# Stage A, last block: spare activation buffers for the residual's later chunks, with all token loads issued early

A Trainium2 kernel in raw Bass, reviewed for correctness before it was run.

## The reference

~~~python
import numpy as np
import jax
import jax.numpy as jnp
def _softmax(x, axis=-1):
    return jax.nn.softmax(x, axis=axis)
def _gelu(x):
    return jax.nn.gelu(x, approximate=True)
def _silu(x):
    return jax.nn.silu(x)
def _sigmoid(x):
    return jax.nn.sigmoid(x)
def _layernorm(x, axis=-1, eps=1e-05):
    m = jnp.mean(x, axis=axis, keepdims=True)
    v = jnp.var(x, axis=axis, keepdims=True)
    return (x - m) / jnp.sqrt(v + eps)
def _scatter_add(tgt, idx, src, axis=0):
    return tgt.at[idx].add(src)
def _segment_sum(src, seg, n):
    return jax.ops.segment_sum(src, seg, n)
kernel_name = 'mk_seq_postln_d1_jaxref_r4_87d275'
def setup_inputs(seed: int=0):
    np.random.seed(seed)
    _w = jnp.asarray
    def _L0_attn_setup():
        import jax, jax.numpy as jnp
        import numpy as np
        D_MODEL = 512
        D_STATE = 64
        D_CONV = 4
        EXPAND = 2
        D_HEAD = 128
        NGROUPS = 1
        CHUNK = 64
        D_INNER = EXPAND * D_MODEL
        NHEADS = D_INNER // D_HEAD
        CONV_DIM = D_INNER + 2 * NGROUPS * D_STATE
        D_IN_PROJ = 2 * D_INNER + 2 * NGROUPS * D_STATE + NHEADS
        BATCH, SEQLEN = (2, 1024)
        EPS = 1e-05
        def _segsum_exp(dA):
            L = dA.shape[-1]
            cum = jnp.cumsum(dA, axis=-1)
            seg = cum[..., :, None] - cum[..., None, :]
            mask = jnp.tril(jnp.ones((L, L), bool))
            return jnp.where(mask, jnp.exp(jnp.where(mask, seg, 0.0)), 0.0)
        def _ssd(x, dt, A, Bm, Cm, D):
            b, l, h, p = x.shape
            g, n = (Bm.shape[2], Bm.shape[3])
            nc = l // CHUNK
            hpg = h // g
            xr = x.reshape(b, nc, CHUNK, h, p)
            dtr = dt.reshape(b, nc, CHUNK, h)
            Bh = jnp.repeat(Bm.reshape(b, nc, CHUNK, g, n), hpg, axis=3)
            Ch = jnp.repeat(Cm.reshape(b, nc, CHUNK, g, n), hpg, axis=3)
            dA = jnp.moveaxis(dtr * A, -1, -2)
            xdt = xr * dtr[..., None]
            Lmat = _segsum_exp(dA)
            Y_diag = jnp.einsum('bcshn,bczhn,bchsz,bczhp->bcshp', Ch, Bh, Lmat, xdt)
            cum = jnp.cumsum(dA, axis=-1)
            decay_states = jnp.exp(cum[..., -1:] - cum)
            states = jnp.einsum('bczhn,bchz,bczhp->bchpn', Bh, decay_states, xdt)
            chunk_decay = jnp.exp(cum[..., -1])
            def step(carry, inp):
                s, dec = inp
                return (carry * dec[..., None, None] + s, carry)
            init = jnp.zeros((b, h, p, n), x.dtype)
            _, prev_states = jax.lax.scan(step, init, (jnp.moveaxis(states, 1, 0), jnp.moveaxis(chunk_decay, 1, 0)))
            prev_states = jnp.moveaxis(prev_states, 0, 1)
            Y_off = jnp.einsum('bcshn,bchpn,bchs->bcshp', Ch, prev_states, jnp.exp(cum))
            y = (Y_diag + Y_off).reshape(b, l, h, p)
            return y + x * D[None, None, :, None]
        def _forward(u, W_in, conv_w, conv_b, dt_bias, A_log, D, norm_w, W_out):
            b, l, _ = u.shape
            zxbcdt = jnp.einsum('bld,ed->ble', u, W_in)
            z = zxbcdt[..., :D_INNER]
            xBC = zxbcdt[..., D_INNER:D_INNER + CONV_DIM]
            dt = jax.nn.softplus(zxbcdt[..., -NHEADS:] + dt_bias)
            xp = jnp.pad(xBC, ((0, 0), (D_CONV - 1, 0), (0, 0)))
            xconv = conv_b
            for k in range(D_CONV):
                xconv = xconv + xp[:, k:k + l, :] * conv_w[:, k]
            xBC = jax.nn.silu(xconv)
            x = xBC[..., :D_INNER].reshape(b, l, NHEADS, D_HEAD)
            Bm = xBC[..., D_INNER:D_INNER + NGROUPS * D_STATE].reshape(b, l, NGROUPS, D_STATE)
            Cm = xBC[..., D_INNER + NGROUPS * D_STATE:].reshape(b, l, NGROUPS, D_STATE)
            A = -jnp.exp(A_log)
            y = _ssd(x, dt, A, Bm, Cm, D).reshape(b, l, D_INNER)
            yg = y * jax.nn.silu(z)
            var = jnp.mean(yg * yg, axis=-1, keepdims=True)
            yn = yg * jax.lax.rsqrt(var + EPS) * norm_w
            return jnp.einsum('ble,de->bld', yn, W_out)
        key = jax.random.key(seed)
        ks = jax.random.split(key, 8)
        u = jax.random.normal(ks[0], (BATCH, SEQLEN, D_MODEL), jnp.float32)
        W_in = jax.random.normal(ks[1], (D_IN_PROJ, D_MODEL), jnp.float32) * D_MODEL ** (-0.5)
        conv_w = jax.random.normal(ks[2], (CONV_DIM, D_CONV), jnp.float32) * 0.2
        conv_b = jnp.zeros((CONV_DIM,), jnp.float32)
        dt = jnp.exp(jax.random.uniform(ks[3], (NHEADS,)) * (np.log(0.1) - np.log(0.001)) + np.log(0.001))
        dt_bias = dt + jnp.log(-jnp.expm1(-dt))
        A_log = jnp.log(jax.random.uniform(ks[4], (NHEADS,), minval=1.0, maxval=16.0))
        D = jnp.ones((NHEADS,), jnp.float32)
        norm_w = jnp.ones((D_INNER,), jnp.float32)
        W_out = jax.random.normal(ks[5], (D_MODEL, D_INNER), jnp.float32) * D_INNER ** (-0.5)
        return dict(u=u, W_in=W_in, conv_w=conv_w, conv_b=conv_b, dt_bias=dt_bias, A_log=A_log, D=D, norm_w=norm_w, W_out=W_out)
    _L0_attn_in = _L0_attn_setup()
    def _L0_ffn_setup():
        import jax, jax.numpy as jnp
        import numpy as np
        D_MODEL = 512
        D_EXPERT = 2048
        EPS = 1e-08
        def ternary_quant(w):
            scale = jnp.mean(jnp.abs(w)) + EPS
            q = jnp.clip(jnp.round(w / scale), -1.0, 1.0) * scale
            return w + jax.lax.stop_gradient(q - w)
        key = jax.random.key(seed)
        k_x, k_up, k_gate, k_down = jax.random.split(key, 4)
        std_in = 1.0 / np.sqrt(D_MODEL)
        std_exp = 1.0 / np.sqrt(D_EXPERT)
        return {'x': jax.random.normal(k_x, (4, 512, D_MODEL), dtype=jnp.float32), 'W_up': jax.random.normal(k_up, (D_EXPERT, D_MODEL), dtype=jnp.float32) * std_in, 'W_gate': jax.random.normal(k_gate, (D_EXPERT, D_MODEL), dtype=jnp.float32) * std_in, 'W_down': jax.random.normal(k_down, (D_MODEL, D_EXPERT), dtype=jnp.float32) * std_exp}
    _L0_ffn_in = _L0_ffn_setup()
    _d = {'L0_attn_u': _L0_attn_in['u'], 'L0_attn_W_in': _L0_attn_in['W_in'], 'L0_attn_conv_w': _L0_attn_in['conv_w'], 'L0_attn_conv_b': _L0_attn_in['conv_b'], 'L0_attn_dt_bias': _L0_attn_in['dt_bias'], 'L0_attn_A_log': _L0_attn_in['A_log'], 'L0_attn_D': _L0_attn_in['D'], 'L0_attn_norm_w': _L0_attn_in['norm_w'], 'L0_attn_W_out': _L0_attn_in['W_out'], 'L0_ffn_W_up': _L0_ffn_in['W_up'], 'L0_ffn_W_gate': _L0_ffn_in['W_gate'], 'L0_ffn_W_down': _L0_ffn_in['W_down']}
    _x0 = _d['L0_attn_u']
    _d['L0_attn_u'] = jax.random.normal(jax.random.fold_in(jax.random.key(seed), 1), (2, 2048, 512), dtype=_x0.dtype)
    del _x0
    return _d
def reference(L0_attn_u, L0_attn_W_in, L0_attn_conv_w, L0_attn_conv_b, L0_attn_dt_bias, L0_attn_A_log, L0_attn_D, L0_attn_norm_w, L0_attn_W_out, L0_ffn_W_up, L0_ffn_W_gate, L0_ffn_W_down):
    def _L0_attn_ref(u, W_in, conv_w, conv_b, dt_bias, A_log, D, norm_w, W_out):
        import jax, jax.numpy as jnp
        import numpy as np
        D_MODEL = 512
        D_STATE = 64
        D_CONV = 4
        EXPAND = 2
        D_HEAD = 128
        NGROUPS = 1
        CHUNK = 64
        D_INNER = EXPAND * D_MODEL
        NHEADS = D_INNER // D_HEAD
        CONV_DIM = D_INNER + 2 * NGROUPS * D_STATE
        D_IN_PROJ = 2 * D_INNER + 2 * NGROUPS * D_STATE + NHEADS
        BATCH, SEQLEN = (2, 1024)
        EPS = 1e-05
        def _segsum_exp(dA):
            L = dA.shape[-1]
            cum = jnp.cumsum(dA, axis=-1)
            seg = cum[..., :, None] - cum[..., None, :]
            mask = jnp.tril(jnp.ones((L, L), bool))
            return jnp.where(mask, jnp.exp(jnp.where(mask, seg, 0.0)), 0.0)
        def _ssd(x, dt, A, Bm, Cm, D):
            b, l, h, p = x.shape
            g, n = (Bm.shape[2], Bm.shape[3])
            nc = l // CHUNK
            hpg = h // g
            xr = x.reshape(b, nc, CHUNK, h, p)
            dtr = dt.reshape(b, nc, CHUNK, h)
            Bh = jnp.repeat(Bm.reshape(b, nc, CHUNK, g, n), hpg, axis=3)
            Ch = jnp.repeat(Cm.reshape(b, nc, CHUNK, g, n), hpg, axis=3)
            dA = jnp.moveaxis(dtr * A, -1, -2)
            xdt = xr * dtr[..., None]
            Lmat = _segsum_exp(dA)
            Y_diag = jnp.einsum('bcshn,bczhn,bchsz,bczhp->bcshp', Ch, Bh, Lmat, xdt)
            cum = jnp.cumsum(dA, axis=-1)
            decay_states = jnp.exp(cum[..., -1:] - cum)
            states = jnp.einsum('bczhn,bchz,bczhp->bchpn', Bh, decay_states, xdt)
            chunk_decay = jnp.exp(cum[..., -1])
            def step(carry, inp):
                s, dec = inp
                return (carry * dec[..., None, None] + s, carry)
            init = jnp.zeros((b, h, p, n), x.dtype)
            _, prev_states = jax.lax.scan(step, init, (jnp.moveaxis(states, 1, 0), jnp.moveaxis(chunk_decay, 1, 0)))
            prev_states = jnp.moveaxis(prev_states, 0, 1)
            Y_off = jnp.einsum('bcshn,bchpn,bchs->bcshp', Ch, prev_states, jnp.exp(cum))
            y = (Y_diag + Y_off).reshape(b, l, h, p)
            return y + x * D[None, None, :, None]
        def _forward(u, W_in, conv_w, conv_b, dt_bias, A_log, D, norm_w, W_out):
            b, l, _ = u.shape
            zxbcdt = jnp.einsum('bld,ed->ble', u, W_in)
            z = zxbcdt[..., :D_INNER]
            xBC = zxbcdt[..., D_INNER:D_INNER + CONV_DIM]
            dt = jax.nn.softplus(zxbcdt[..., -NHEADS:] + dt_bias)
            xp = jnp.pad(xBC, ((0, 0), (D_CONV - 1, 0), (0, 0)))
            xconv = conv_b
            for k in range(D_CONV):
                xconv = xconv + xp[:, k:k + l, :] * conv_w[:, k]
            xBC = jax.nn.silu(xconv)
            x = xBC[..., :D_INNER].reshape(b, l, NHEADS, D_HEAD)
            Bm = xBC[..., D_INNER:D_INNER + NGROUPS * D_STATE].reshape(b, l, NGROUPS, D_STATE)
            Cm = xBC[..., D_INNER + NGROUPS * D_STATE:].reshape(b, l, NGROUPS, D_STATE)
            A = -jnp.exp(A_log)
            y = _ssd(x, dt, A, Bm, Cm, D).reshape(b, l, D_INNER)
            yg = y * jax.nn.silu(z)
            var = jnp.mean(yg * yg, axis=-1, keepdims=True)
            yn = yg * jax.lax.rsqrt(var + EPS) * norm_w
            return jnp.einsum('ble,de->bld', yn, W_out)
        return _forward(u, W_in, conv_w, conv_b, dt_bias, A_log, D, norm_w, W_out)
    def _L0_ffn_ref(x, W_up, W_gate, W_down):
        import jax, jax.numpy as jnp
        import numpy as np
        D_MODEL = 512
        D_EXPERT = 2048
        EPS = 1e-08
        def ternary_quant(w):
            scale = jnp.mean(jnp.abs(w)) + EPS
            q = jnp.clip(jnp.round(w / scale), -1.0, 1.0) * scale
            return w + jax.lax.stop_gradient(q - w)
        wu = ternary_quant(W_up)
        wg = ternary_quant(W_gate)
        wd = ternary_quant(W_down)
        up = jnp.einsum('bsd,ed->bse', x, wu)
        gate = jnp.einsum('bsd,ed->bse', x, wg)
        hidden = jax.nn.silu(up) * gate
        return jnp.einsum('bse,de->bsd', hidden, wd)
    x = L0_attn_u
    x = _layernorm(x + _L0_attn_ref(x, L0_attn_W_in, L0_attn_conv_w, L0_attn_conv_b, L0_attn_dt_bias, L0_attn_A_log, L0_attn_D, L0_attn_norm_w, L0_attn_W_out), axis=-1)
    x = _layernorm(x + _L0_ffn_ref(x, L0_ffn_W_up, L0_ffn_W_gate, L0_ffn_W_down), axis=-1)
    return x
_drawn_inputs = setup_inputs
def setup_inputs(seed=0):
    import zlib
    import numpy as np
    out = dict(_drawn_inputs(seed))
    spreads = {'L0_attn_conv_b': (0.0, 0.1), 'L0_attn_D': (1.0, 0.2), 'L0_attn_norm_w': (1.0, 0.2)}
    factors = {}
    for name, (base, spread) in spreads.items():
        noise = np.random.default_rng([zlib.crc32(name.encode()), seed]).standard_normal(out[name].shape)
        drawn = base * np.exp(spread * noise) if base else spread * noise
        out[name] = jnp.asarray(drawn.astype(out[name].dtype))
    for name, factor in factors.items():
        out[name] = (out[name] * factor).astype(out[name].dtype)
    return out
~~~

## The kernel before

This version passed the check below.

Parts that the change does not touch are left out, as marked.

~~~python
from contextlib import ExitStack
import concourse.bass as bass
from concourse import mybir
F32 = mybir.dt.float32
F16 = mybir.dt.float16
ALU = mybir.AluOpType
ACT = mybir.ActivationFunctionType
AX = mybir.AxisListType
P = 128
D = 512
NB = 8
T = 512
C = T // P
H = 8
N = 64
KD = D // P
QC = H + 1
KF = 16
COL_CB = 2 * H * P
COL_DT = COL_CB + 2 * N
WCOL = COL_DT + H
FW = KF * D
QW = FW // NB // 2
SU = 16.0
SW = 64.0
SY = 64.0
SX = 64.0
INV = 1.0 / (SU * SW)
XS = SY / (2.0 * SU * SW)
EPS = 1e-5
EPS_Q = 1e-8
ULP = 2.0 ** -23
BIG = 3
TILES = 2 * H + 1
SLOTS = 10
CB_AT = 7
DT_V = 9
PIECES = [(COL_CB, 2 * N + H)] + [(c0, 512) for c0 in range(0, COL_CB, 512)]
N_IN, N_ABS = len(PIECES), 12
def wait(eng, sem, value):
    if isinstance(value, int) and value <= 0:
        return
    eng.wait_ge(sem, value)
def wait_apart(eng, sem, value, passed):
    wait(eng, sem, value)
    if not isinstance(value, int):
# ... lines 47 to 74 left out
def build(nc, a, out):
    with ExitStack() as ctx:
        keep = {
            "cum_dram": nc.dram_tensor("cum_dram", [2, C, H, P], F32, kind="Internal").ap(),
            "tern_dram": nc.dram_tensor("tern_dram", [3, NB, P, 2 * QW], F16, kind="Internal").ap(),
            "x1_dram": nc.dram_tensor("x1_dram", [NB, C, P, D], F32, kind="Internal").ap(),
            "weights": ctx.enter_context(nc.sbuf_tensor("weights", [P, 2 * KD * WCOL], F16)),
            "ident": ctx.enter_context(nc.sbuf_tensor("ident", [P, P], F32)),
            "ffn_scale": ctx.enter_context(nc.sbuf_tensor("ffn_scale", [P, 3], F32)),
            "exponent": ctx.enter_context(nc.sbuf_tensor("exponent", [P, C], F32)),
            "raw": ctx.enter_context(nc.sbuf_tensor("raw", [P, 2, 2048], F32)),
            "xin_in": ctx.enter_context(nc.semaphore("xin_in")),
            "tern_in": [ctx.enter_context(nc.semaphore(f"tern_in{w}")) for w in range(3)],
        }
        keep["passed"] = {e: ctx.enter_context(nc.semaphore(f"passed_{e}")) for e in ("sp", "pe", "pool", "dve")}
        stage_a(nc, a, keep)
        stage_b(nc, keep, out)
def stage_a(nc, a, keep):
# ... lines 93 to 95 left out
    with ExitStack() as ctx:
        def sb(name, shape, dt=F32):
            return ctx.enter_context(nc.sbuf_tensor(name, shape, dt))
        def sem(name):
            return ctx.enter_context(nc.semaphore(name))
        def bank(name):
            return ctx.enter_context(nc.psum_tensor(name, [P, 512], F32))
# ... lines 103 to 120 left out
        xdt = wide[:, 0, 2 * T:4 * T].rearrange("p (b c t) -> p b c t", b=2, c=C)
        u_tok = wide[:, 1, 0:2 * D].rearrange("p (b d) -> p b d", b=2)
        res = wide[:, 1, 2 * D:4 * D].rearrange("p (b d) -> p b d", b=2)
        raw = keep["raw"]
        y_hi, y_lo = (raw[:, k, :].bitcast(F16).rearrange("p (h t) -> p h t", h=H) for k in range(2))
# ... lines 126 to 139 left out
        last_lo = conv_buf[:, 0:H * T // 2].bitcast(F16).rearrange("p (h t) -> p h t", h=H)
        th = sb("th", [P, 2, T])
        thz = sb("thz", [P, 2, T])
        halo = sb("halo", [P, 2, QC, 3])
        x_ch = sb("x_ch", [P, H, T])
# ... lines 145 to 165 left out
        cum_t = sb("cum_t", [C * H, P])
        stats = sb("stats", [P, 2, 6])
        mv = sb("mv", [P, 2, 2])
        var_e = sb("var_e", [P, 2])
        rstd = sb("rstd", [P, 2])
        ms = sb("ms", [P, C])
        rms = sb("rms", [P, C])
        ring = [bank(f"ring{k}") for k in range(BIG)]
        p_turn, p_st, p_y, p_misc, p_ssq = (bank(x) for x in ("p_turn", "p_st", "p_y", "p_misc", "p_ssq"))
        consts_in = sem("consts_in")
# ... lines 176 to 178 left out
        u_in = sem("u_in")
        utok_in = [sem(f"utok_in{k}") for k in range(2)]
        cumt_out = sem("cumt_out")
        cumb_in = [sem(f"cumb_in{h}") for h in range(H)]
        x1_out = [sem(f"x1_out{k}") for k in range(2)]
        tern_out = [sem(f"tern_out{k}") for k in range(2)]
        made = sem("made")
# ... lines 186 to 199 left out
        big_full = sem("big_full")
        big_free = [sem(f"big_free{k}") for k in range(BIG)]
        halo_ok = sem("halo_ok")
        tap_ok = sem("tap_ok")
        th_ok = sem("th_ok")
        silu_ok = sem("silu_ok")
        thz_ok = sem("thz_ok")
        misc_full = sem("misc_full")
        misc_free = sem("misc_free")
        dt_v = sem("dt_v")
        dt_a = sem("dt_a")
        cum_ok = sem("cum_ok")
        dec_ok = sem("dec_ok")
        turn_full = sem("turn_full")
        turn_free = sem("turn_free")
        seg_ok = sem("seg_ok")
        e_ok = sem("e_ok")
        grow_ok = sem("grow_ok")
        cdec_ok = sem("cdec_ok")
        bdec_ok = sem("bdec_ok")
        st0_ok = sem("st0_ok")
        m_ok = sem("m_ok")
        st_full = sem("st_full")
        st_ok = sem("st_ok")
        y_full = sem("y_full")
        y_ok = sem("y_ok")
        yg_ok = sem("yg_ok")
        yhi_ok = sem("yhi_ok")
        ylo_ok = sem("ylo_ok")
        sq_ok = sem("sq_ok")
        sqsum_ok = sem("sqsum_ok")
        ssq_full = sem("ssq_full")
        ms_ok = sem("ms_ok")
        rms_ok = sem("rms_ok")
        stat_ok = sem("stat_ok")
        mv_ok = sem("mv_ok")
        var_ok = sem("var_ok")
        rstd_ok = sem("rstd_ok")
        x1_ok = sem("x1_ok")
        def raw_piece(m):
            w = PIECES[m][1]
            return raw[:, m % 2, 0:KD * w].rearrange("p (k e) -> p k e", k=KD)
        def gated_parts(n):
            return (last_hi, last_lo) if is_at(n, NB - 1) else (y_hi, y_lo)
        def late_chunk(t, s):
            return s // 2 if is_at(t, NB - 1) and s % 2 == 1 and 0 < s < 2 * C else None
        def raw_arrived(m):
            return raw_in[m % 2], 16 * (m // 2 + 1)
        def abs_buffer(i):
            return wide[:, i % 4, :] if i % 4 < 2 else raw[:, i % 4 - 2, :]
        def run_steps(eng, step):
            step(0, 0)
            with eng.Fori(0, (NB - 2) // 2) as i:
                step(i * 2 + 1, 1)
                step(i * 2 + 2, 0)
            step(NB - 1, 1)
            step(NB, 0)
        block = ctx.enter_context(nc.Block())
        @block.sync
        def _(sp):
            def load_raw(m):
                if m >= 2:
                    sp.wait_ge(w_hi_ok, m - 1)
                    sp.wait_ge(w_lo_ok, m - 1)
                c0, w = PIECES[m]
                sp.dma_start(raw_piece(m), a["w_in"][:, :, c0:c0 + w]).then_inc(raw_in[m % 2], 16)
            def load_abs(i):
                if i >= 4:
                    k, count = abs_engine(i - 4)
                    sp.wait_ge(abs_ok[k], count)
                elif i >= 2:
                    sp.wait_ge(w_lo_ok, N_IN)
                    sp.wait_ge(w_hi_ok, N_IN)
                sp.dma_start(abs_buffer(i).rearrange("p (n q) -> p n q", n=2),
                             a["w_ffn"][i // 4, 2 * (i % 4):2 * (i % 4) + 2].rearrange("n p q -> p n q")).then_inc(abs_in[i % 4], 16)
            def store_cum(n, par):
                wait_apart(sp, misc_free, n * 3 + 2, passed["sp"])
                sp.dma_start(cum_dram[par].rearrange("c h p -> (c h) p"), cum_t[:, :]).then_inc(cumt_out, 16)
                sp.wait_ge(cumt_out, n * 16 + 16)
            def load_cum(n, par, h):
                wait_apart(sp, seg_ok, n * H + (h + 1 - H), passed["sp"])
                wait_apart(sp, grow_ok, n * H + (h + 1 - H), passed["sp"])
                src = cum_dram[par, :, h, :].rearrange("(o c) p -> o c p", o=1).broadcast_to([P, C, P])
                sp.dma_start(cum_b[:, h, :, :], src).then_inc(cumb_in[h], 16)
            def store_x1(n, c):
                wait_apart(sp, x1_ok, n * C + (c + 1), passed["sp"])
                sp.dma_start(x1_dram[n, c], res[:, c % 2, :]).then_inc(x1_out[c % 2], 16)
            def load_utok(n, c):
                wait_apart(sp, stat_ok, n * C + (c - 1), passed["sp"])
                sp.dma_start(u_tok[:, c % 2, :], a["u_tok"][n, c]).then_inc(utok_in[c % 2], 16)
            load_raw(0)
            sp.dma_start(u_raw, a["u_t"][0]).then_inc(u_in, 16)
            load_raw(1)
            for dst, src in ((conv_w[:, :, :], a["conv_w"]), (conv_b[:, :], a["conv_b"]), (norm_w[:, :], a["norm_w"])):
                sp.dma_start(dst, src).then_inc(consts_in, 16)
            for dst, src in ((dt_bias, a["dt_bias"]), (a_log, a["a_log"]), (d_skip, a["d_skip"])):
                sp.dma_start(dst[:, :], src.rearrange("(o h) -> o h", o=1).broadcast_to([P, H])).then_inc(consts_in, 16)
            load_raw(2)
            load_abs(0)
            load_raw(3)
            load_abs(1)
            load_raw(4)
            sp.dma_start(cum_b[:, :, :, :].rearrange("p h c t -> p (h c t)"), a["w_out"]).then_inc(wout_in, 16)
            for i in range(2, N_ABS):
                load_abs(i)
            store_cum(0, 0)
            sp.wait_ge(wout_ok, 3)
            for h in range(H):
                load_cum(0, 0, h)
            k, count = abs_engine(N_ABS - 3)
            sp.wait_ge(abs_ok[k], count)
            def step(t, par):
                for s in range(SLOTS):
                    if s == 0 and not (is_at(t, NB) or is_at(t, NB - 1)):
                        wait_apart(sp, silu_ok, t * 10 + 10, passed["sp"])
                        sp.dma_start(u_raw, a["u_t"][t + 1]).then_inc(u_in, 16)
                    late = late_chunk(t, s - 1)
                    if late is not None:
                        if late < 2:
                            load_utok(t - 1, late + 2)
                        store_x1(t - 1, late)
                    if s == 0 and not (is_at(t, 0) or is_at(t, NB - 1)):
                        load_utok(t - 1, 2)
                        load_utok(t - 1, 3)
                        store_x1(t - 1, 0)
                        store_x1(t - 1, 1)
                    if s == 1 and not (is_at(t, 0) or is_at(t, NB - 1)):
                        store_x1(t - 1, 2)
                        store_x1(t - 1, 3)
                    if is_at(t, NB):
                        continue
                    if s == (8 if is_at(t, NB - 1) else 2):
                        load_utok(t, 0)
                        load_utok(t, 1)
                    if s <= 5:
                        wait_apart(sp, tern_ok, t * 6 + (s - 1), passed["sp"])
                        sp.dma_start(raw_q[:, s % 2, :],
                                     a["w_ffn"][s // 2, t, :, (s % 2) * QW:(s % 2 + 1) * QW]).then_inc(rawq_in[s % 2], 16)
                    if 3 <= s <= 8:
                        k = s - 3
                        wait_apart(sp, tern_ok, t * 6 + (k + 1), passed["sp"])
                        sp.dma_start(tern_dram[k // 2, t, :, (k % 2) * QW:(k % 2 + 1) * QW],
                                     tern[:, k % 2, :]).then_inc(tern_out[k % 2], 16)
                    if is_at(t, NB - 1):
                        if s == 9:
                            sp.wait_ge(big_full, chunk_count(NB - 2, C - 1))
                            sp.dma_start(raw[:, 0, :].rearrange("p (c d) -> p c d", c=C),
                                         x1_dram[0].rearrange("c p d -> p c d")).then_inc(keep["xin_in"], 16)
                            sp.wait_ge(big_full, tile_count(NB - 1, TILES - 1))
                            for k in range(2):
                                sp.wait_ge(tern_out[k], 16 * NB * 3)
                            for w in range(2):
                                sp.dma_start(weights[:, w * FW:(w + 1) * FW].rearrange("p (n q) -> p n q", n=NB),
                                             tern_dram[w].rearrange("n p q -> p n q")).then_inc(keep["tern_in"][w], 16)
                        continue
                    if s == 7:
                        store_cum(t + 1, 1 - par)
                        for h in range(7):
                            load_cum(t + 1, 1 - par, h)
                    if s == 8:
                        load_cum(t + 1, 1 - par, 7)
            run_steps(sp, step)
            for k in range(2):
                sp.wait_ge(x1_out[k], 16 * NB * C // 2)
                sp.wait_ge(tern_out[k], 16 * NB * 3)
        @block.tensor
        def _(pe):
            def dt_proj(n):
                pe.wait_ge(u_lo_ok, n + 1)
                if is_at(n, 0):
                    pe.wait_ge(w_lo_ok, 1)
# ... lines 371 to 388 left out
            def tile(n, j):
                b, used = tile_bank(n, j)
                wait(pe, big_free[b], used)
                col = tile_column(j)
                if is_at(n, 0) and col % 512 == 0 and col < COL_CB:
                    pe.wait_ge(w_lo_ok, col // 512 + 2)
                i = 0
                for k in range(KD):
                    for us, ws in ((u_hi, 0), (u_lo, 0), (u_hi, 1)):
                        mm = pe.matmul(ring[b][:, :], w_in[:, ws, k, col:col + P], us[:, k * T:(k + 1) * T],
                                       start=(i == 0), stop=(i == 3 * KD - 1))
                        i += 1
                mm.then_inc(big_full, 1)
            def chunk_out(n, c, heads=range(H)):
                b, used = chunk_bank(n, c)
                if 0 in heads:
                    pe.wait_ge(big_free[b], used)
                if c == 0:
                    if is_at(n, 0):
                        pe.wait_ge(wout_ok, 3)
                hi, lo = gated_parts(n)
                for h in heads:
                    if c == 0 and (h == 0 or h >= H - 2):
                        pe.wait_ge(ylo_ok, n * H + max(h + 1, H - 2))
                    for ys, ws in ((hi, 0), (hi, 1), (lo, 0)):
                        mm = pe.matmul(ring[b][:, :], ys[:, h, c * P:(c + 1) * P], w_out[:, ws, h, :],
                                       start=(h == 0 and ys is hi and ws == 0),
                                       stop=(h == H - 1 and ys is lo))
                if H - 1 in heads:
                    mm.then_inc(big_full, 1)
            def cb(t):
                pe.wait_ge(silu_ok, silu_count(t, CB_AT))
                pe.wait_ge(misc_free, t * 3 + 2)
                for c in range(C):
# ... lines 423 to 425 left out
            def turn_b(t):
                wait_apart(pe, turn_free, t * 9, passed["pe"])
                for c in range(C):
                    mm = pe.transpose(p_turn[:, c * N:(c + 1) * N], b_ch[:, c * P:(c + 1) * P], ident[0:N, 0:N])
                mm.then_inc(turn_full, 1)
            def turn_x(t, h):
                pe.wait_ge(turn_free, t * 9 + (h + 1))
                if h == 1:
                    pe.wait_ge(silu_ok, silu_count(t, QC - 1))
                for c in range(C):
                    mm = pe.transpose(p_turn[:, c * P:(c + 1) * P], x_ch[:, h, c * P:(c + 1) * P], ident[:, :])
# ... lines 437 to 469 left out
            def step(t, par):
                for s in range(SLOTS):
                    if is_at(t, NB - 1):
                        if s < 2 * C:
                            chunk_out(t - 1, s // 2, range(0, H // 2) if s % 2 == 0 else range(H // 2, H))
                    elif s <= 1 and not is_at(t, 0):
                        chunk_out(t - 1, 2 * s)
# ... lines 477 to 509 left out
        def _(act):
# ... lines 511 to 525 left out
            def conv_in(n, par, i):
# ... lines 527 to 532 left out
                wait(act, tap_ok, v * 3 - 3)
                wait(act, silu_ok, silu_count(n, i - 2))
                act.activation(pre[:, buf, 3:3 + T], ring[b][:, :], ACT.Copy, scale=INV)
                act.activation(acc[:, buf, :], ring[b][:, :], ACT.Identity, bias=tap_bias[:, q:q + 1],
                               scale=tap3[:, q:q + 1]).then_inc(big_free[b], 1)
            def conv_tanh(n, par, i):
                v = n * QC + i
                buf = (par + i) % 2
                act.wait_ge(tap_ok, v * 3 + 3)
                act.activation(th[:, buf, :], acc[:, buf, :], ACT.Tanh,
                               scale=1.0 if i == CB_AT else 1.0 / XS).then_inc(th_ok, 1)
            def z_tanh(n, h):
                b, _ = tile_bank(n, tile_of_z(h))
                act.wait_ge(big_full, tile_count(n, tile_of_z(h)))
                if h >= 2:
                    b2, used2 = tile_bank(n, tile_of_z(h - 2))
                    act.wait_ge(big_free[b2], used2 + 1)
                act.activation(thz[:, h % 2, :], ring[b][:, :], ACT.Tanh, scale=0.5 * INV).then_inc(thz_ok, 1)
            def dt_exp(n):
                act.wait_ge(dt_v, n * DT_V + 2)
# ... lines 553 to 646 left out
        def _(pool):
# ... lines 648 to 668 left out
            def rms_root(n):
                pool.wait_ge(ms_ok, n + 1)
                pool.tensor_tensor(rms[:, :], ms[:, :], exponent[:, :], ALU.pow).then_inc(rms_ok, 1)
            def norm_root(n, c):
                pool.wait_ge(var_ok, n * C + (c + 1))
# ... lines 674 to 682 left out
            def state0(t, par, h):
                wait_apart(pool, y_full, t * H + (h - 1), passed["pool"])
                pool.tensor_copy(st[0:N, h % 2, 0, :], carry[:, par, h, :]).then_inc(st0_ok, 1)
            def c_decay(t, h):
# ... lines 687 to 694 left out
            def y_low(t, h):
                wait_apart(pool, yhi_ok, t * H + (h + 1), passed["pool"])
                hi, lo = gated_parts(t)
                pool.tensor_tensor(lo[:, h, :], yg[:, :], hi[:, h, :], ALU.subtract).then_inc(ylo_ok, 1)
            def add_squares(t, h):
                pool.wait_ge(sq_ok, t * H + (h + 1))
                wait(pool, sqsum_ok, t * (H - 1) + (h - 1))
                pool.tensor_tensor(sq_sum[:, :], sq_sum[:, :], sq[:, :], ALU.add).then_inc(sqsum_ok, 1)
            def step(t, par):
                for s in range(SLOTS):
# ... lines 705 to 717 left out
                    if is_at(t, NB - 1) and s == 1:
                        rms_root(t - 1)
                    if late_chunk(t, s - 1) is not None:
                        norm_root(t - 1, late_chunk(t, s - 1))
                    if s <= 1 and not (is_at(t, 0) or is_at(t, NB - 1)):
                        norm_root(t - 1, 2 * s)
                        norm_root(t - 1, 2 * s + 1)
            run_steps(pool, step)
        @block.vector
        def _(dve):
# ... lines 728 to 732 left out
            def abs_piece(i):
                if abs_engine(i)[0] != 1:
                    return
                dve.wait_ge(abs_in[i % 4], 16 * (i // 4 + 1))
                dve.tensor_reduce(abs_sum[:, i // 4, i % 4:i % 4 + 1], abs_buffer(i), AX.X, ALU.add,
                                  apply_absolute_value=True).then_inc(abs_ok[1], 1)
            def split_u(n):
# ... lines 740 to 742 left out
            def conv(n, par, i):
# ... lines 744 to 746 left out
                buf = (par + i) % 2
                dve.wait_ge(big_free[b], used + 1)
                dve.tensor_copy(pre[:, buf, 0:3], halo[:, par, q, :]).then_inc(halo_ok, 1)
                dve.wait_ge(halo_ok, v + 1)
                dve.tensor_copy(halo[:, par, q, :], pre[:, buf, T:T + 3])
                for k in range(3):
# ... lines 753 to 755 left out
                    dve.scalar_tensor_tensor(acc[:, buf, :], pre[:, buf, tap:tap + T], taps[:, q, tap:tap + 1],
                                             acc[:, buf, :], ALU.mult, ALU.add).then_inc(tap_ok, 1)
            def silu(n, par, i):
                q = conv_weights(i)
# ... lines 760 to 762 left out
                if q < H:
                    dve.scalar_tensor_tensor(x_ch[:, q, :], th[:, buf, :], 1.0, acc[:, buf, :], ALU.add,
                                             ALU.mult).then_inc(silu_ok, 1)
                    return
                wait(dve, cdec_ok, n * H)
                dve.scalar_tensor_tensor(c_ch[:, :], th[0:N, buf, :], 1.0, acc[0:N, buf, :], ALU.add,
                                         ALU.mult).then_inc(silu_ok, 1)
                dve.scalar_tensor_tensor(b_ch[:, :], th[N:P, buf, :], 1.0, acc[N:P, buf, :], ALU.add,
                                         ALU.mult).then_inc(silu_ok, 1)
            def z_gate(n, h):
                b, used = tile_bank(n, tile_of_z(h))
                dve.wait_ge(thz_ok, n * H + (h + 1))
                wait(dve, yg_ok, n * H + (h + 1 - H))
                dve.scalar_tensor_tensor(z_ch[:, h, :], thz[:, h % 2, :], 1.0, ring[b][:, :], ALU.add,
                                         ALU.mult).then_inc(big_free[b], 1)
            def dt_first(n):
                base = n * DT_V
                dve.wait_ge(misc_full, n * 4 + 1)
                dve.scalar_tensor_tensor(dt_x[:, :, :], p_misc[:, 0:C * H].rearrange("p (c h) -> p c h", c=C), INV,
                                         dt_bias[:, :].unsqueeze(1).broadcast_to([P, C, H]), ALU.mult,
                                         ALU.add).then_inc(dt_v, 1)
                dve.wait_ge(dt_v, base + 1)
                dve.scalar_tensor_tensor(dt_n[:, :, :], dt_x[:, :, :], -1.0, dt_x[:, :, :], ALU.mult,
                                         ALU.min).then_inc(dt_v, 1)
            def dt_second(n):
                base = n * DT_V
                dve.wait_ge(dt_a, n * 2 + 1)
                dve.tensor_scalar(dt_w[:, :, :], dt_e[:, :, :], 1.0, 1.0 + ULP, ALU.add, ALU.max).then_inc(dt_v, 1)
                dve.wait_ge(dt_v, base + 3)
                dve.tensor_scalar(dt_m[:, :, :], dt_w[:, :, :], -1.0, None, ALU.add).then_inc(dt_v, 1)
                dve.wait_ge(dt_v, base + 4)
                dve.reciprocal(dt_r[:, :, :], dt_m[:, :, :]).then_inc(dt_v, 1)
            def dt_third(n, par):
# ... lines 796 to 802 left out
                dve.scalar_tensor_tensor(dts[:, par, :, :], dt_x[:, :, :], 0.0, dt_s[:, :, :], ALU.max,
                                         ALU.add).then_inc(dt_v, 1)
                dve.wait_ge(dt_v, base + 8)
                dve.tensor_tensor(da[:, :, :], dts[:, par, :, :], a_neg[:, :].unsqueeze(1).broadcast_to([P, C, H]),
# ... lines 807 to 822 left out
            def b_read(t):
                dve.wait_ge(turn_full, t * 9 + 1)
                wait(dve, bdec_ok, t * H)
                dve.tensor_copy(b_tok[:, :, :], p_turn[:, 0:C * N].rearrange("p (c n) -> p c n", c=C)).then_inc(turn_free, 1)
            def x_dt(t, par, h):
                dve.wait_ge(turn_full, t * 9 + (h + 2))
                wait(dve, y_full, t * H + (h - 1))
                dve.tensor_tensor(xdt[:, h % 2, :, :], p_turn[:, :].rearrange("p (c e) -> p c e", c=C),
                                  dts[:, par, :, h:h + 1].broadcast_to([P, C, P]), ALU.mult).then_inc(turn_free, 1)
            def within(t, h):
                dve.wait_ge(e_ok, t * H + (h + 1))
                if h == 0:
                    dve.wait_ge(misc_free, t * 3 + 3)
                dve.tensor_tensor(seg[:, h % 2, :, :], seg[:, h % 2, :, :], cb_mask[:, :, :], ALU.mult).then_inc(m_ok, 1)
            def state_update(t, par, h, c):
                if c == 0:
                    dve.wait_ge(st_full, t * H + (h + 1))
                    dve.wait_ge(grow_ok, t * H + (h + 1))
                    dve.wait_ge(st0_ok, t * H + (h + 1))
                else:
                    dve.wait_ge(st_ok, t * 32 + (h * 4 + c))
                dst = st[0:N, h % 2, c + 1, :] if c < C - 1 else carry[:, par, h, :]
                dve.scalar_tensor_tensor(dst, st[0:N, h % 2, c, :], grow[:, h % 2, c, P - 1:P],
                                         p_st[0:N, c * P:(c + 1) * P], ALU.mult, ALU.add).then_inc(st_ok, 1)
            def skip(t, h):
                dve.wait_ge(y_full, t * H + (h + 1))
                wait(dve, yg_ok, t * H + h)
                dve.scalar_tensor_tensor(y_ch[:, :], x_ch[:, h, :], d_skip[:, h:h + 1], p_y[:, :],
                                         ALU.mult, ALU.add).then_inc(y_ok, 1)
            def mean_square(n):
                k = (SY * SW) ** 2
                dve.wait_ge(ssq_full, n + 1)
                dve.tensor_scalar(ms[:, :], p_ssq[:, 0:C], k / (H * P), k * EPS, ALU.mult, ALU.add).then_inc(ms_ok, 1)
            def residual(n, c):
                b, used = chunk_bank(n, c)
                dve.wait_ge(big_full, chunk_count(n, c))
                if c == 0:
                    dve.wait_ge(rms_ok, n + 1)
                dve.wait_ge(utok_in[c % 2], n * 32 + 16 * (c // 2 + 1))
                wait(dve, x1_out[c % 2], n * 32 + 16 * (c // 2))
                dve.scalar_tensor_tensor(res[:, c % 2, :], ring[b][:, :], rms[:, c:c + 1], u_tok[:, c % 2, :],
                                         ALU.mult, ALU.add).then_inc(big_free[b], 1)
                dve.wait_ge(big_free[b], used + 1)
                dve.bn_stats(stats[:, c % 2, :], res[:, c % 2, :]).then_inc(stat_ok, 1)
                wait_apart(dve, stat_ok, n * C + (c + 1), passed["dve"])
                dve.bn_aggr(mv[:, c % 2, :], stats[:, c % 2, :]).then_inc(mv_ok, 1)
                dve.wait_ge(mv_ok, n * C + (c + 1))
                dve.tensor_scalar(var_e[:, c % 2:c % 2 + 1], mv[:, c % 2, 1:2], EPS, None, ALU.add).then_inc(var_ok, 1)
            def normalise(n, c):
                dve.wait_ge(rstd_ok, n * C + (c + 1))
                dve.tensor_scalar(res[:, c % 2, :], res[:, c % 2, :], mv[:, c % 2, 0:1], rstd[:, c % 2:c % 2 + 1],
                                  ALU.subtract, ALU.mult).then_inc(x1_ok, 1)
            def quantise(t, k):
                w, half = k // 2, k % 2
                dve.wait_ge(rawq_in[half], t * 48 + 16 * (k // 2 + 1))
                dve.tensor_scalar(tneg[:, half, :], raw_q[:, half, :], nthr[:, w:w + 1], -1.0, ALU.is_ge,
                                  ALU.add).then_inc(tneg_ok, 1)
                dve.wait_ge(tneg_ok, t * 6 + (k + 1))
                wait(dve, tern_out[half], t * 48 + 16 * (k // 2))
                dve.scalar_tensor_tensor(tern[:, half, :], raw_q[:, half, :], thr[:, w:w + 1], tneg[:, half, :],
                                         ALU.is_gt, ALU.add).then_inc(tern_ok, 1)
            dve.memset(ones[:, :], 1.0)
            dve.memset(halo[:, :, :, :], 0.0)
            w_lo(0)
            split_u(0)
            w_lo(1)
            dve.wait_ge(consts_in, 16 * 6)
            for q, k in ((slice(0, H), 0.5 * XS), (slice(H, QC), 0.5)):
                dve.tensor_scalar(taps[:, q, :], conv_w[:, q, :], k, None, ALU.mult).then_inc(consts_ok, 1)
                dve.tensor_scalar(tap_bias[:, q], conv_b[:, q], k, None, ALU.mult).then_inc(consts_ok, 1)
                dve.tensor_scalar(tap3[:, q], conv_w[:, q, 3], k * INV, None, ALU.mult).then_inc(consts_ok, 1)
            dve.tensor_scalar(norm_s[:, :], norm_w[:, :], SW, None, ALU.mult).then_inc(consts_ok, 1)
            dve.wait_ge(a_exp, 1)
            dve.tensor_scalar(a_neg[:, :], a_pos[:, :], -1.0, None, ALU.mult).then_inc(consts_ok, 1)
            dve.wait_ge(consts_ok, 8)
            dt_first(0)
            dt_second(0)
            dt_third(0, 0)
            w_lo(2)
            done = 0
            for h in range(H):
                if h == CB_AT:
                    conv(0, 0, CB_AT)
                i = h if h < CB_AT else QC - 1
                conv(0, 0, i)
                if h == CB_AT:
                    silu(0, 0, CB_AT)
                if h == 0:
                    cum_read(0, 0)
                    cum_turned(0)
# ... lines 913 to 921 left out
            def ffn_scales():
                for k, count in (abs_engine(N_ABS - 2), abs_engine(N_ABS - 1)):
                    dve.wait_ge(abs_ok[k], count)
                dve.tensor_reduce(abs_col[:, :], abs_sum[:, :, :], AX.X, ALU.add).then_inc(abs_col_ok, 1)
                dve.wait_ge(abs_full, 1)
                dve.tensor_scalar(ffn_scale[:, :], p_ssq[:, 0:3], 1.0 / (FW * P), EPS_Q, ALU.mult, ALU.add).then_inc(scale_ok, 1)
                dve.wait_ge(scale_ok, 1)
                dve.tensor_scalar(thr[:, :], ffn_scale[:, :], 0.5, None, ALU.mult).then_inc(scale_ok, 1)
                dve.tensor_scalar(nthr[:, :], ffn_scale[:, :], -0.5, None, ALU.mult).then_inc(scale_ok, 1)
                dve.wait_ge(scale_ok, 3)
            def step(t, par):
                if is_at(t, NB):
# ... lines 934 to 939 left out
                    return
                more = not is_at(t, NB - 1)
                for s in range(SLOTS):
                    before = s <= 1 and not (is_at(t, 0) or is_at(t, NB - 1))
                    late = late_chunk(t, s)
                    if s == 0:
# ... lines 946 to 980 left out
                    if is_at(t, NB - 1) and s == 1:
                        mean_square(t - 1)
                    if late is not None:
                        residual(t - 1, late)
                    if late_chunk(t, s - 1) is not None:
                        normalise(t - 1, late_chunk(t, s - 1))
                    if is_at(t, 0) and s == 0:
                        abs_piece(N_ABS - 1)
                    if is_at(t, 0) and s == 1:
                        ffn_scales()
                    if s == (1 if is_at(t, 0) else 0) and more:
                        split_u(t + 1)
                    if s >= 2 and more:
# ... lines 994 to 1004 left out
                    if s >= 2 and more:
                        silu(t + 1, 1 - par, s - 2 if s < 9 else QC - 1)
            run_steps(dve, step)
def stage_b(nc, keep, out):
    tern_dram, x1_dram = keep["tern_dram"], keep["x1_dram"]
    weights, ident, ffn_scale, exponent = keep["weights"], keep["ident"], keep["ffn_scale"], keep["exponent"]
    passed = keep["passed"]
    with ExitStack() as ctx:
        def sb(name, shape, dt=F32):
            return ctx.enter_context(nc.sbuf_tensor(name, shape, dt))
        def sem(name):
            return ctx.enter_context(nc.semaphore(name))
        def bank(name):
            return ctx.enter_context(nc.psum_tensor(name, [P, 512], F32))
# ... lines 1019 to 1074 left out
        def _(sp):
            def load_x(n):
                wait_apart(sp, px_full, n * KD, passed["sp"])
                sp.dma_start(x_in[:, :, :], x1_dram[n].rearrange("c p d -> p c d")).then_inc(xin_in, 16)
            def load_res(n, c):
                wait_apart(sp, res_ok, n * C + (c - 1), passed["sp"])
                sp.dma_start(x_res[:, c % 2, :], x1_dram[n, c]).then_inc(xres_in[c % 2], 16)
            def store(n, c):
                wait_apart(sp, y_ok, n * C + (c + 1), passed["sp"])
                sp.dma_start(out[n, c], y[:, c % 2, :]).then_inc(y_out[c % 2], 16)
            load_x(1)
# ... lines 1086 to 1153 left out
        def _(act):
# ... lines 1155 to 1159 left out
            def hidden(n, par, m):
                act.wait_ge(up_full, n * KF + (m + 1))
                wait(act, act_ok, n * KF + (m - 1))
                act.activation(th[:, m % 2, :], p_up[m % 2][:, :], ACT.Tanh, scale=tanh_scale[:, 0:1]).then_inc(th_ok, 1)
                act.wait_ge(hid_ok, n * KF + (m + 1))
                if m == 0:
# ... lines 1166 to 1190 left out
        def _(dve):
# ... lines 1192 to 1207 left out
            def residual(n, c):
                dve.wait_ge(down_full, n * C + (c + 1))
                dve.wait_ge(xres_in[c % 2], n * 32 + 16 * (c // 2 + 1))
                dve.scalar_tensor_tensor(res[:, c % 2, :], p_down[c % 2][:, :], out_scale[:, 0:1], x_res[:, c % 2, :],
                                         ALU.mult, ALU.add).then_inc(res_ok, 1)
                dve.wait_ge(res_ok, n * C + (c + 1))
                dve.bn_stats(stats[:, c % 2, :], res[:, c % 2, :]).then_inc(stat_ok, 1)
                wait_apart(dve, stat_ok, n * C + (c + 1), passed["dve"])
                dve.bn_aggr(mv[:, c % 2, :], stats[:, c % 2, :]).then_inc(mv_ok, 1)
                dve.wait_ge(mv_ok, n * C + (c + 1))
                dve.tensor_scalar(var_e[:, c % 2:c % 2 + 1], mv[:, c % 2, 1:2], EPS, None, ALU.add).then_inc(var_ok, 1)
            def normalise(n, c):
                dve.wait_ge(rstd_ok, n * C + (c + 1))
# ... lines 1221 to 1252 left out
def kernel(L0_attn_u, L0_attn_W_in, L0_attn_conv_w, L0_attn_conv_b, L0_attn_dt_bias, L0_attn_A_log, L0_attn_D,
# ... lines 1254 to 1287 left out
    a = {k[3:]: nc.dram_tensor(k, v.shape, mybir.dt.from_np(v.dtype), kind="ExternalInput").ap() for k, v in arrays.items()}
    out = nc.dram_tensor("out", (NB, C, P, D), F32, kind="ExternalOutput").ap()
# ... lines 1290 to 1294 left out
~~~

## The change

The change shortens the tail of stage A. In the last block the tanh buffers `th` and `thz` are no longer needed, so chunks 2 and 3 use them in place of `u_tok` and `res`. All four token loads of that block can then be issued together in slot 8 of the last main step. Chunks 2 and 3 also no longer wait for the stores of chunks 0 and 1 before they write their results.

~~~diff
--- before.py
+++ after.py
@@ -240,8 +240,12 @@
             w = PIECES[m][1]
             return raw[:, m % 2, 0:KD * w].rearrange("p (k e) -> p k e", k=KD)
         def gated_parts(n):
             return (last_hi, last_lo) if is_at(n, NB - 1) else (y_hi, y_lo)
+        def residual_buffers(n, c):
+            if is_at(n, NB - 1) and c >= 2:
+                return th[:, c % 2, :], thz[:, c % 2, :]
+            return u_tok[:, c % 2, :], res[:, c % 2, :]
         def late_chunk(t, s):
             return s // 2 if is_at(t, NB - 1) and s % 2 == 1 and 0 < s < 2 * C else None
         def raw_arrived(m):
             return raw_in[m % 2], 16 * (m // 2 + 1)
@@ -282,12 +286,15 @@
                 src = cum_dram[par, :, h, :].rearrange("(o c) p -> o c p", o=1).broadcast_to([P, C, P])
                 sp.dma_start(cum_b[:, h, :, :], src).then_inc(cumb_in[h], 16)
             def store_x1(n, c):
                 wait_apart(sp, x1_ok, n * C + (c + 1), passed["sp"])
-                sp.dma_start(x1_dram[n, c], res[:, c % 2, :]).then_inc(x1_out[c % 2], 16)
+                sp.dma_start(x1_dram[n, c], residual_buffers(n, c)[1]).then_inc(x1_out[c % 2], 16)
             def load_utok(n, c):
-                wait_apart(sp, stat_ok, n * C + (c - 1), passed["sp"])
-                sp.dma_start(u_tok[:, c % 2, :], a["u_tok"][n, c]).then_inc(utok_in[c % 2], 16)
+                if is_at(n, NB - 1) and c >= 2:
+                    sp.wait_ge(silu_ok, NB * 10)
+                else:
+                    wait_apart(sp, stat_ok, n * C + (c - 1), passed["sp"])
+                sp.dma_start(residual_buffers(n, c)[0], a["u_tok"][n, c]).then_inc(utok_in[c % 2], 16)
             load_raw(0)
             sp.dma_start(u_raw, a["u_t"][0]).then_inc(u_in, 16)
             load_raw(1)
             for dst, src in ((conv_w[:, :, :], a["conv_w"]), (conv_b[:, :], a["conv_b"]), (norm_w[:, :], a["norm_w"])):
@@ -318,18 +325,22 @@
                         if late < 2:
                             load_utok(t - 1, late + 2)
                         store_x1(t - 1, late)
                     if s == 0 and not (is_at(t, 0) or is_at(t, NB - 1)):
-                        load_utok(t - 1, 2)
-                        load_utok(t - 1, 3)
+                        if not is_at(t, NB):
+                            load_utok(t - 1, 2)
+                            load_utok(t - 1, 3)
                         store_x1(t - 1, 0)
                         store_x1(t - 1, 1)
                     if s == 1 and not (is_at(t, 0) or is_at(t, NB - 1)):
                         store_x1(t - 1, 2)
                         store_x1(t - 1, 3)
                     if is_at(t, NB):
                         continue
-                    if s == (8 if is_at(t, NB - 1) else 2):
+                    if is_at(t, NB - 1) and s == 8:
+                        for c in range(C):
+                            load_utok(t, c)
+                    if s == 2 and not is_at(t, NB - 1):
                         load_utok(t, 0)
                         load_utok(t, 1)
                     if s <= 5:
                         wait_apart(sp, tern_ok, t * 6 + (s - 1), passed["sp"])
@@ -858,20 +869,23 @@
                 dve.wait_ge(big_full, chunk_count(n, c))
                 if c == 0:
                     dve.wait_ge(rms_ok, n + 1)
                 dve.wait_ge(utok_in[c % 2], n * 32 + 16 * (c // 2 + 1))
-                wait(dve, x1_out[c % 2], n * 32 + 16 * (c // 2))
-                dve.scalar_tensor_tensor(res[:, c % 2, :], ring[b][:, :], rms[:, c:c + 1], u_tok[:, c % 2, :],
-                                         ALU.mult, ALU.add).then_inc(big_free[b], 1)
+                u_c, res_c = residual_buffers(n, c)
+                if not (is_at(n, NB - 1) and c >= 2):
+                    wait(dve, x1_out[c % 2], n * 32 + 16 * (c // 2))
+                dve.scalar_tensor_tensor(res_c, ring[b][:, :], rms[:, c:c + 1], u_c, ALU.mult,
+                                         ALU.add).then_inc(big_free[b], 1)
                 dve.wait_ge(big_free[b], used + 1)
-                dve.bn_stats(stats[:, c % 2, :], res[:, c % 2, :]).then_inc(stat_ok, 1)
+                dve.bn_stats(stats[:, c % 2, :], res_c).then_inc(stat_ok, 1)
                 wait_apart(dve, stat_ok, n * C + (c + 1), passed["dve"])
                 dve.bn_aggr(mv[:, c % 2, :], stats[:, c % 2, :]).then_inc(mv_ok, 1)
                 dve.wait_ge(mv_ok, n * C + (c + 1))
                 dve.tensor_scalar(var_e[:, c % 2:c % 2 + 1], mv[:, c % 2, 1:2], EPS, None, ALU.add).then_inc(var_ok, 1)
             def normalise(n, c):
                 dve.wait_ge(rstd_ok, n * C + (c + 1))
-                dve.tensor_scalar(res[:, c % 2, :], res[:, c % 2, :], mv[:, c % 2, 0:1], rstd[:, c % 2:c % 2 + 1],
+                res_c = residual_buffers(n, c)[1]
+                dve.tensor_scalar(res_c, res_c, mv[:, c % 2, 0:1], rstd[:, c % 2:c % 2 + 1],
                                   ALU.subtract, ALU.mult).then_inc(x1_ok, 1)
             def quantise(t, k):
                 w, half = k // 2, k % 2
                 dve.wait_ge(rawq_in[half], t * 48 + 16 * (k // 2 + 1))
~~~

## The check

The check is the build for the chip, then a run in the instruction-level simulator with its race detector on. The run must end, and the outputs must be finite and agree with the reference within bounds. The ways it can end:

A. it passes
B. a data race: two accesses to the same memory (SBUF, PSUM or DRAM) that nothing orders, a PSUM bank conflict among them
C. a semaphore race: a wait that different increments can meet, or an increment or clear that is not ordered with a wait and can change what the wait sees
D. deadlock or hang: instructions wait on each other for ever, whether the build finds the cycle, the simulator stops, or the run times out
E. NaN or inf turns up in an output or on the way
F. wrong values: finite, but they differ from the reference by more than the check allows
G. a read of memory that was never written or still holds another tile's data, or an access out of bounds
H. the build refuses the kernel: no space, an operand or instruction that the hardware rules do not allow, or a check of the builder such as low-precision accumulation
I. the chip stops the program with an error

## The review, before the run

The change acts only where `is_at(n, NB - 1)` holds, so block 7 is traced with c = 0..3.

**`th` as load target.** ACT writes it in `conv_tanh` and DVE reads it in `silu`. Each block adds 10 to `silu_ok`: eight x tiles, plus two for the B/C tile. `sp.wait_ge(silu_ok, NB * 10)` waits for 80, the last silu of block 7, and those run during t = 6. No visible code writes `th` later. Safe.

**`thz` as result.** DVE writes it in `residual(7, 2)` and `residual(7, 3)`. Those wait for `big_full`, which needs `chunk_out`, then `ylo_ok`, `yhi_ok`, the gating, and so every `z_gate` and `z_tanh` of block 7. Safe.

**Shapes.** `th` and `thz` are `[P, 2, T]` F32 with T = D = 512. Their slices match `u_tok` and `res`. Safe.

**Dropped `x1_out` wait.** Chunk 2 no longer writes `res[:, 0, :]`, so the store of chunk 0 is not overwritten. `mv`, `var_e` and `rstd` are still reused by parity. The old wait already forced `normalise(7, 0)` ahead of `residual(7, 2)` in DVE's program. The `big_free`, `stat_ok` and `var_ok` increments of chunk 2 therefore come from later DVE instructions. Pool overwrites `rstd` only after `var_ok` reaches 31. Safe if a later DVE increment implies that earlier DVE work is done. The kernel already relies on this for the `halo` copy, which carries no increment.

**`x1_out` counts.** Stores (7,0) and (7,2) may now be in flight together on `x1_out[0]`. The only later wait is the final one for `16 * NB * C // 2` = 256, which needs both. Safe.

**Deadlock.** At t = 7, slot 8, SP needs `stat_ok` at 27 and 28, from `residual(6, 2)` and `residual(6, 3)`. DVE runs those in slots 5 and 7, and SP has already stored chunk (6,3). The wait for 80 was met long before. No cycle found.

**`utok_in`, the least trusted place.** Before the change, `load_utok(7, 2)` waited for `stat_ok` >= 29. That is `bn_stats` of chunk 0, which comes after DVE's wait on the chunk 0 load. Only one load per `utok_in[k]` was ever in flight.

Now `for c in range(C): load_utok(t, c)` issues 0, 1, 2, 3 back to back. The guard for c >= 2 is only `silu_ok`, already met. Nothing waits for load 0 before load 2 starts, yet both end in `.then_inc(utok_in[c % 2], 16)`.

The numbers for `utok_in[0]`:
- It stands at 7*32 = 224 when block 7's loads begin.
- `residual(7, 0)` waits for `n * 32 + 16 * (c // 2 + 1)` = 240.
- The loads of chunks 0 and 2 each add 16, ending at 256.

Either load's 16, or a mixture of both, can raise 224 to 240. The wait does not show that `u_tok[:, 0, :]` has landed. Chunks 1 and 3 have the same fault on `utok_in[1]`.

Being on one SP queue does not help. The Trainium skill page "DMA: Bandwidth & Descriptors" says that completion is not FIFO per issuing engine and asks for one semaphore per in-flight slot. Other loads in the kernel follow that rule: `cumb_in` has one semaphore per head, and `rawq_in` and `raw_in` alternate with a consumer wait before reuse. Separate buffers remove the memory conflict but not the shared count.

DVE reaches the wait well after slot 8, so the values are probably right in one simulated run. The increment of load 2 is still unordered with the wait for 240, and a race detector should report that whatever the timing. It might instead be reported as a data race on `u_tok`. A pass would need the detector to treat DMAs of one queue as completing in order.

Chances: A 10%, B 9%, C 75%, D 2%, E 0.5%, F 1%, G 1%, H 1%, I 0.5%.

Forecast: C

## The result

The version failed with a semaphore race.

~~~text
SemaphoreRace: DVE (I-7310) waits for semaphore $118 utok_in0 >= 240, which can be met by SP (I-655) (incremented it to 240) and also by SP (I-659) (incremented it to 256): on hardware the wait may pass after either.
~~~

## The repair

A later version passed the same check. Against the failing version:

~~~diff
--- before.py
+++ after.py
@@ -172,18 +172,19 @@
         rms = sb("rms", [P, C])
         ring = [bank(f"ring{k}") for k in range(BIG)]
         p_turn, p_st, p_y, p_misc, p_ssq = (bank(x) for x in ("p_turn", "p_st", "p_y", "p_misc", "p_ssq"))
         consts_in = sem("consts_in")
         raw_in = [sem(f"raw_in{k}") for k in range(2)]
         abs_in = [sem(f"abs_in{k}") for k in range(4)]
         rawq_in = [sem(f"rawq_in{k}") for k in range(2)]
         u_in = sem("u_in")
         utok_in = [sem(f"utok_in{k}") for k in range(2)]
+        utok_late_in = [sem(f"utok_late_in{k}") for k in range(2)]
         cumt_out = sem("cumt_out")
         cumb_in = [sem(f"cumb_in{h}") for h in range(H)]
         x1_out = [sem(f"x1_out{k}") for k in range(2)]
         tern_out = [sem(f"tern_out{k}") for k in range(2)]
         made = sem("made")
         consts_ok = sem("consts_ok")
         a_exp = sem("a_exp")
         w_hi_ok = sem("w_hi_ok")
         w_lo_ok = sem("w_lo_ok")
@@ -239,18 +240,22 @@
         def raw_piece(m):
             w = PIECES[m][1]
             return raw[:, m % 2, 0:KD * w].rearrange("p (k e) -> p k e", k=KD)
         def gated_parts(n):
             return (last_hi, last_lo) if is_at(n, NB - 1) else (y_hi, y_lo)
         def residual_buffers(n, c):
             if is_at(n, NB - 1) and c >= 2:
                 return th[:, c % 2, :], thz[:, c % 2, :]
             return u_tok[:, c % 2, :], res[:, c % 2, :]
+        def utok_arrived(n, c):
+            if is_at(n, NB - 1) and c >= 2:
+                return utok_late_in[c % 2], 16
+            return utok_in[c % 2], n * 32 + 16 * (c // 2 + 1)
         def late_chunk(t, s):
             return s // 2 if is_at(t, NB - 1) and s % 2 == 1 and 0 < s < 2 * C else None
         def raw_arrived(m):
             return raw_in[m % 2], 16 * (m // 2 + 1)
         def abs_buffer(i):
             return wide[:, i % 4, :] if i % 4 < 2 else raw[:, i % 4 - 2, :]
         def run_steps(eng, step):
             step(0, 0)
             with eng.Fori(0, (NB - 2) // 2) as i:
@@ -287,19 +292,19 @@
                 sp.dma_start(cum_b[:, h, :, :], src).then_inc(cumb_in[h], 16)
             def store_x1(n, c):
                 wait_apart(sp, x1_ok, n * C + (c + 1), passed["sp"])
                 sp.dma_start(x1_dram[n, c], residual_buffers(n, c)[1]).then_inc(x1_out[c % 2], 16)
             def load_utok(n, c):
                 if is_at(n, NB - 1) and c >= 2:
                     sp.wait_ge(silu_ok, NB * 10)
                 else:
                     wait_apart(sp, stat_ok, n * C + (c - 1), passed["sp"])
-                sp.dma_start(residual_buffers(n, c)[0], a["u_tok"][n, c]).then_inc(utok_in[c % 2], 16)
+                sp.dma_start(residual_buffers(n, c)[0], a["u_tok"][n, c]).then_inc(utok_arrived(n, c)[0], 16)
             load_raw(0)
             sp.dma_start(u_raw, a["u_t"][0]).then_inc(u_in, 16)
             load_raw(1)
             for dst, src in ((conv_w[:, :, :], a["conv_w"]), (conv_b[:, :], a["conv_b"]), (norm_w[:, :], a["norm_w"])):
                 sp.dma_start(dst, src).then_inc(consts_in, 16)
             for dst, src in ((dt_bias, a["dt_bias"]), (a_log, a["a_log"]), (d_skip, a["d_skip"])):
                 sp.dma_start(dst[:, :], src.rearrange("(o h) -> o h", o=1).broadcast_to([P, H])).then_inc(consts_in, 16)
             load_raw(2)
             load_abs(0)
@@ -863,19 +868,19 @@
             def mean_square(n):
                 k = (SY * SW) ** 2
                 dve.wait_ge(ssq_full, n + 1)
                 dve.tensor_scalar(ms[:, :], p_ssq[:, 0:C], k / (H * P), k * EPS, ALU.mult, ALU.add).then_inc(ms_ok, 1)
             def residual(n, c):
                 b, used = chunk_bank(n, c)
                 dve.wait_ge(big_full, chunk_count(n, c))
                 if c == 0:
                     dve.wait_ge(rms_ok, n + 1)
-                dve.wait_ge(utok_in[c % 2], n * 32 + 16 * (c // 2 + 1))
+                dve.wait_ge(*utok_arrived(n, c))
                 u_c, res_c = residual_buffers(n, c)
                 if not (is_at(n, NB - 1) and c >= 2):
                     wait(dve, x1_out[c % 2], n * 32 + 16 * (c // 2))
                 dve.scalar_tensor_tensor(res_c, ring[b][:, :], rms[:, c:c + 1], u_c, ALU.mult,
                                          ALU.add).then_inc(big_free[b], 1)
                 dve.wait_ge(big_free[b], used + 1)
                 dve.bn_stats(stats[:, c % 2, :], res_c).then_inc(stat_ok, 1)
                 wait_apart(dve, stat_ok, n * C + (c + 1), passed["dve"])
                 dve.bn_aggr(mv[:, c % 2, :], stats[:, c % 2, :]).then_inc(mv_ok, 1)
~~~

## Which parts matter

Each of these was run through the same check:

- only the part of the repair at lines 181 to 181 (from `cumt_out = sem("cumt_out")`) of the failing version: failed with a semaphore race, as before
- the repair without its part at lines 296 to 296 (from `sp.dma_start(residual_buffers(n, c)[0], a["u_tok"][n, c]).then_inc(uto`) of the failing version: failed with a semaphore race, as before
- the repair without its part at lines 872 to 872 (from `dve.wait_ge(utok_in[c % 2], n * 32 + 16 * (c // 2 + 1))`) of the failing version: deadlocked ("DeadlockException: Deadlock detected! / simulate(): machine quiescent with 12 timeline(s) still parked — deadlock: /   core 0 I-5240: parked on SemWait { wait: SyncWait { sync_type: semaphore, id: 189, ant_name: Some("var_ok"), wait_mode: sem_ge_imm, wait_value: Some(31), wait_reg: None }, receive_overhead_ns: 35 }")

## Why

The fault is one shared count. `load_utok` ends in `.then_inc(utok_in[c % 2], 16)`, so chunks 0 and 2 of a block raise `utok_in[0]`, and chunks 1 and 3 raise `utok_in[1]`. The change issues all four loads of the last block in one loop, `for c in range(C): load_utok(t, c)`.

The arithmetic for `utok_in[0]` with n = 7 gives the message. Seven blocks with two loads of 16 leave the count at 224. `residual(7, 0)` waits for `n * 32 + 16 * (c // 2 + 1)` = 224 + 16 = 240. In program order load (7, 0) brings the count to 240 and load (7, 2) brings it to 256. Those are the two SP increments in the message, I-655 and I-659. If increments from load (7, 2) make up part of the 16, the wait for 240 can pass although load (7, 0) has not fully landed. The wait for 256 is not ambiguous, because it needs both increments.

Before the change, load (7, 2) waited for `stat_ok` at 7*4 + (2 - 1) = 29. The 29th increment is the `bn_stats` of chunk 0, which stands after DVE's wait for 240 in `residual`. The second increment could therefore not come before the first wait had passed. The new guard, `sp.wait_ge(silu_ok, NB * 10)`, shows that `th` is free. It says nothing about load (7, 0) or about DVE's wait.

The repair gives the late loads their own semaphores, `utok_late_in`. `utok_arrived` returns `utok_late_in[c % 2], 16` for chunks 2 and 3 of the last block, and the load and the wait both take their semaphore from it. Each late semaphore gets one load, so 16 has one meaning. In block 7, `utok_in[k]` now gets only the load of chunk k, from 224 to 240. This is a cure: the last 16 that each of these DVE waits needs can come from one load only.

The runs of parts agree:
- With the declaration alone, the race stays, since nothing uses the new semaphores.
- Without the load's line, the late loads still raise `utok_in`, and the race stays.
- Without the wait's line, the run deadlocks. `residual(7, 2)` waits for `utok_in[0]` at 256, but that count now ends at 240. Its increment of `var_ok` to 7*4 + 3 = 31 comes later in DVE's code. `pool.wait_ge(var_ok, n * C + (c + 1))` in `norm_root(7, 2)` asks for 31, which fits the one parked line that is printed. That DVE itself is parked on `utok_in0` is read from the code; that line is not printed.

Load and wait must therefore move together. A repair without the `utok_arrived` helper was not run, but both edited lines call it.

`residual_buffers`, the early issue of the loads, the `silu_ok` guard and the dropped `x1_out` wait are all unchanged in the version that passed, so none of them fails the check once the late loads have their own semaphores. The failing run names only `utok_in0`. The same arithmetic applies to `utok_in[1]`, but no message shows it. Whether the values were wrong in the failing run is not shown either.

## On a chip

It could do harm: DVE could pass the wait for 240 on increments from load (7, 2) and add stale data from `u_tok[:, 0, :]` into the residual. This rests on the Trainium skill page "DMA: Bandwidth & Descriptors", which says that completion is not FIFO per issuing engine and reports stale partitions on trn2 when two DMAs in flight shared a semaphore. How often it would happen in this kernel is not shown; in `residual(7, 0)` DVE reaches the wait after its waits on `big_full` and `rms_ok`.

## The review in hindsight

The review was right, and the deciding step was to compare the guard on load (7, 2) before and after the change. It noted that `stat_ok` >= 29 had come after DVE's wait on the chunk 0 load, and that `silu_ok` >= 80 carries no such order. It then put numbers to the shared count, 224, 240 and 256, and the last two are the values in the tool's message.

It also kept two questions apart: whether the buffers are disjoint, which they are, and whether the count still identifies a load, which it does not. Its alternative, a data race on `u_tok`, was not what the tool reported first.

The paragraph on the dropped `x1_out` wait rested on a condition, "Safe if a later DVE increment implies that earlier DVE work is done". The review supported it only by the kernel's existing habit. The version that passed keeps that change, so the check raised no objection to it.

## What to carry to other kernels

When loads are moved earlier into spare buffers, check the semaphore as well as the memory: a guard that kept the buffer safe may also have kept two increments of one count apart. For each wait, list every DMA that may raise that semaphore before the wait passes; if the value is not the total of them all, so that different DMAs, or a mixture of their increments, can bring it to the value, give each load in flight its own semaphore or issue the later load only after the wait has passed. Change the increment and the wait together: here the repair without the load's line raced as before, and without the wait's line it deadlocked.
